# A change to a kernel

A Trainium2 kernel in Tile for eight cores. Each change is traced through the code before it is run; then its result is given, and at the end why.

## The inputs

From the reference program:

~~~python
kernel_name = 'mk_adj_resnorm_d2_adj_r2_01cb90'
~~~

The reference program's inputs, by name, type and shape, before any split over the cores:

~~~text
x: bfloat16 [128, 128, 128]
adj: bfloat16 [128, 128]
L0_gnn_W1: bfloat16 [256, 128]
L0_gnn_b1: bfloat16 [256]
L0_gnn_g1: bfloat16 [256]
L0_gnn_be1: bfloat16 [256]
L0_gnn_W2: bfloat16 [128, 256]
L0_gnn_b2: bfloat16 [128]
L0_gnn_g2: bfloat16 [128]
L0_gnn_be2: bfloat16 [128]
L1_gnn_Wg0: bfloat16 [128, 128]
L1_gnn_bg0: bfloat16 [128]
L1_gnn_Wg1: bfloat16 [128, 128]
L1_gnn_bg1: bfloat16 [128]
L1_gnn_Wih: bfloat16 [4, 512, 128]
L1_gnn_Whh: bfloat16 [4, 512, 128]
L1_gnn_bih: bfloat16 [4, 512]
L1_gnn_bhh: bfloat16 [4, 512]
~~~

## The kernel

This version passes the check below.

~~~python
from concourse import mybir
BF = mybir.dt.bfloat16
F32 = mybir.dt.float32
ACT = mybir.ActivationFunctionType
ALU = mybir.AluOpType
AX = mybir.AxisListType
GROUPS = [list(range(8))]
EPS = 1e-5
NB = 16
NS = 4
GB = NB // NS
ROWS = 16384.0
GATE = {"i": 0, "o": 3, "f": 1, "g": 2}
SIGNAL = 110.0
LEAD = 5000.0
GRAIN = 60.0
def input_shard_spec():
    return {"x": (("core_a", "core_b", "hbm"), None, None)}
def kernel(tc, ins, outs):
    nc = tc.nc
    out = outs[0]
    pe, dve, act, pool = nc.tensor, nc.vector, nc.scalar, nc.gpsimd
    def mm(o, l, r, start, stop=True):
        pe.matmul(o, l, r, start=start, stop=stop, skip_group_check=True)
    with (
        tc.sbuf_pool(name="const", bufs=1) as cp,
        tc.sbuf_pool(name="work", bufs=2) as wp,
        tc.psum_pool(name="psg", bufs=8) as psg,
    ):
        def bank(n=512, dt=F32):
            return psg.tile([128, 512 if dt == F32 else 1024], dt, name="g")[:, 0:n]
        act.preload_act_table_set("sigmoid_and_others")
        adjn = cp.tile([128, 128], BF, name="adjn")
        nc.sync.dma_start(out=adjn[:], in_=ins["adj"][:, :])
        x = cp.tile([128, NB, 128], BF, name="x")
        for i in range(4):
            eng = nc.scalar if i % 2 == 0 else nc.sync
            eng.dma_start(out=x[:, 4 * i:4 * i + 4, :], in_=ins["x"][4 * i:4 * i + 4].rearrange("b n d -> n b d"))
        w1n = cp.tile([128, 2, 128], BF, name="w1n")
        nc.scalar.dma_start(out=w1n[:], in_=ins["L0_gnn_W1"].rearrange("(c p) d -> p c d", p=128))
        w2n = cp.tile([128, 256], BF, name="w2n")
        nc.sync.dma_start(out=w2n[:], in_=ins["L0_gnn_W2"][:, :])
        wihn = cp.tile([128, 4, 4, 128], BF, name="wihn")
        nc.sync.dma_start(out=wihn[:], in_=ins["L1_gnn_Wih"].rearrange("s (p r) h -> p s r h", r=4))
        vec = cp.tile([6, 128], BF, name="vec")
        nc.sync.dma_start(out=vec[0:2, :], in_=ins["L0_gnn_g1"].rearrange("(c p) -> c p", p=128))
        nc.sync.dma_start(out=vec[2:4, :], in_=ins["L0_gnn_be1"].rearrange("(c p) -> c p", p=128))
        nc.sync.dma_start(out=vec[4:5, :], in_=ins["L0_gnn_g2"].rearrange("(c p) -> c p", p=128))
        nc.sync.dma_start(out=vec[5:6, :], in_=ins["L0_gnn_be2"].rearrange("(c p) -> c p", p=128))
        whhn = cp.tile([128, 3, 4, 128], BF, name="whhn")
        nc.sync.dma_start(out=whhn[:], in_=ins["L1_gnn_Whh"][1:4].rearrange("s (p r) h -> p s r h", r=4))
        wg = cp.tile([128, 2, 128], BF, name="wg")
        nc.sync.dma_start(out=wg[:, 0, :], in_=ins["L1_gnn_Wg0"][:, :])
        nc.sync.dma_start(out=wg[:, 1, :], in_=ins["L1_gnn_Wg1"][:, :])
        bvec = cp.tile([32, 128], BF, name="bvec")
        bias2 = cp.tile([128, 16, 128], BF, name="bias2")
        bgb = cp.tile([128, 2, 128], BF, name="bgb")
        ones = cp.tile([128, 512], BF, name="ones")
        idf = cp.tile([128, 128], F32, name="idf")
        dve.memset(idf[:], 0.0)
        dve.memset(ones[:], 1.0)
        pool.affine_select(out=idf[:], in_=idf[:], compare_op=ALU.not_equal, fill=1.0, base=0, pattern=[[-1, 128]], channel_multiplier=1)
        wps = bank()
        for _ in range(4):
            mm(wps[:], ones[:, 0:128], ones[:], True)
        idx = cp.tile([128, 129], BF, name="idx")
        dve.memset(idx[:, 128:129], 1.0)
        mhalf = cp.tile([128, 16], F32, name="mhalf")
        dve.memset(mhalf[:], -0.5)
        onec = cp.tile([128, 1], F32, name="onec")
        dve.memset(onec[:], 1.0)
        yr = cp.tile([128, NB, 132], BF, name="yr")
        dve.memset(yr[:, :, 128:129], 1.0)
        dve.memset(bias2[:], 0.0)
        for row, src in enumerate(("L1_gnn_bih", "L1_gnn_bhh")):
            nc.sync.dma_start(out=bvec[16 * row:16 * row + 16, :], in_=ins[src].rearrange("s (g p) -> (s g) p", p=128))
            nc.sync.dma_start(out=bias2[row:row + 1], in_=ins[src].rearrange("s (g p) -> (s g) p", p=128).unsqueeze(0))
        for i, src in enumerate(("L1_gnn_bg0", "L1_gnn_bg1")):
            nc.sync.dma_start(out=bgb[:, i, :], in_=ins[src].rearrange("(o p) -> o p", o=1).to_broadcast([128, 128]))
        dve.tensor_copy(idx[:, 0:128], idf[:])
        idb = idx[:, 0:128]
        noti = cp.tile([128, 128], F32, name="noti")
        dve.tensor_scalar(noti[:], idf[:], -1.0, 1.0, op0=ALU.mult, op1=ALU.add)
        ap = bank(129)
        mm(ap[:], adjn[:], idx[:], True)
        for _ in range(4):
            mm(wps[:], adjn[:], ones[:], True)
        junk = cp.tile([128, 128], F32, name="junk")
        dg = cp.tile([128, 2], F32, name="dg")
        dve.scalar_tensor_tensor(junk[:], adjn[:], 1.0, noti[:], ALU.mult, ALU.mult, accum_out=dg[:, 0:1])
        dve.scalar_tensor_tensor(dg[:, 1:2], ap[:, 128:129], 1.0, dg[:, 0:1], ALU.add, ALU.add)
        dinv = cp.tile([128, 1], F32, name="dinv")
        pool.tensor_tensor(dinv[:], dg[:, 1:2], mhalf[:, 0:1], ALU.pow)
        ant = cp.tile([128, 128], F32, name="ant")
        dve.tensor_tensor(ant[:], ap[:, 0:128], idf[:], ALU.add)
        bT = cp.tile([128, 128], BF, name="bT")
        dve.tensor_scalar(bT[:], ant[:], dinv[:], None, op0=ALU.mult)
        adi = cp.tile([128, 256], BF, name="adi")
        dve.tensor_copy(adi[:, 0:128], ap[:, 0:128])
        dve.tensor_copy(adi[:, 128:256], idf[:])
        adjT = adi[:, 0:128]
        for k in range(4):
            ps = bank()
            mm(ps, bT[:], x[:, 4 * k:4 * k + 4, :], True)
            o = yr[:, 4 * k:4 * k + 4, 0:128]
            src = ps.rearrange("p (b d) -> p b d", d=128)
            if k % 2 == 0:
                act.activation(o, src, ACT.Copy, scale=dinv[:, 0:1])
            else:
                dve.tensor_scalar(o, src, dinv[:], None, op0=ALU.mult)
        ps = bank(256, BF)
        for c in range(2):
            pe.transpose(ps[:, 128 * c:128 * c + 128], w1n[:, c, :], idb)
        w1t = cp.tile([128, 256], BF, name="w1t")
        act.copy(w1t[:], ps)
        gp = bank(129)
        for b in range(NB):
            mm(gp, yr[:, b, 0:128], yr[:, b, 0:129], b == 0, b == NB - 1)
        gh = cp.tile([128, 129], BF, name="gh")
        dve.tensor_copy(gh[:], gp)
        gl = cp.tile([128, 129], BF, name="gl")
        dve.tensor_tensor(gl[:], gp, gh[:], ALU.subtract)
        tp = bank(258)
        for i, part in enumerate((gh, gl)):
            for c in range(2):
                mm(tp[:, 129 * c:129 * c + 129], w1t[:, 128 * c:128 * c + 128], part[:], i == 0 and c == 0, i == 1)
        st1 = cp.tile([128, 6], F32, name="st1")
        ysum = tp.rearrange("p (c d) -> p c d", c=2)[:, :, 128]
        dve.tensor_scalar(st1[:, 0:2], ysum, 1.0 / ROWS, None, op0=ALU.mult)
        dve.tensor_scalar(st1[:, 2:4], ysum, -1.0 / ROWS, None, op0=ALU.mult)
        for c in range(2):
            dve.scalar_tensor_tensor(junk[:], tp[:, 129 * c:129 * c + 128], 1.0 / ROWS, w1n[:, c, :], ALU.mult, ALU.mult,
                                     accum_out=st1[:, 4 + c:5 + c])
        ev1 = cp.tile([128, 9, 6], F32, name="ev1")
        ev2 = cp.tile([128, 9, 3], F32, name="ev2")
        for ev, n in ((ev1, 2), (ev2, 1)):
            dve.memset(ev[:, 8, 0:2 * n], 0.0)
            dve.memset(ev[:, 8, 2 * n:3 * n], EPS)
        ev3 = [cp.tile([128, 8, 384], BF, name="ev3_%d" % g) for g in range(NS)]
        ev4 = [cp.tile([128, 8, 128], BF, name="ev4_%d" % g) for g in range(NS)]
        with tc.collective(replica_groups=GROUPS, shared_outs=[ev1[:, 0:8], ev2[:, 0:8]] + [e[:] for e in ev3 + ev4], sems=2 + 2 * NS) as cc:
            def bcast(dst, src, k):
                inc = cc.remote_dma_broadcast_einops(dst[:, 0:8], src[:], remote_sem=cc.sems[k], repeat="R p f -> S p R f")
                cc.wait_inc(cc.sems[k], inc, acquire=[dst[:, 0:8]])
            bcast(ev1, st1, 0)
            yT = cp.tile([128, NB, 128], BF, name="yT")
            for i in range(4):
                ps = bank(512, BF)
                for b in range(4):
                    pe.transpose(ps[:, 128 * b:128 * b + 128], yr[:, 4 * i + b, 0:128], idb)
                (act.copy if i % 2 == 0 else dve.tensor_copy)(
                    yT[:, 4 * i:4 * i + 4, :], ps.rearrange("p (b n) -> p b n", n=128))
            ps = bank(6, BF)
            pe.transpose(ps[:], vec[:], idb[0:6, 0:6])
            vc = cp.tile([128, 6], F32, name="vc")
            act.copy(vc[:], ps[:])
            ps = bank(256, BF)
            for c in range(2):
                pe.transpose(ps[:, 128 * c:128 * c + 128], w2n[:, 128 * c:128 * c + 128], idb)
            w2t = cp.tile([128, 2, 128], BF, name="w2t")
            dve.tensor_copy(w2t[:], ps[:].rearrange("p (c o) -> p c o", c=2))
            def bn_coeffs(ev, n, gam, bet, nm):
                s = cp.tile([128, 3 * n], F32, name=nm + "s")
                dve.tensor_reduce(s[:], ev[:].rearrange("p r f -> p f r"), AX.X, ALU.add)
                var = cp.tile([128, n], F32, name=nm + "v")
                for c in range(n):
                    dve.scalar_tensor_tensor(var[:, c:c + 1], s[:, c:c + 1], s[:, n + c:n + c + 1],
                                             s[:, 2 * n + c:2 * n + c + 1], ALU.mult, ALU.add)
                rstd = cp.tile([128, n], F32, name=nm + "r")
                pool.tensor_tensor(rstd[:], var[:], mhalf[:, 0:n], ALU.pow)
                sc = cp.tile([128, n], F32, name=nm + "sc")
                dve.tensor_tensor(sc[:], rstd[:], gam, ALU.mult)
                sh = cp.tile([128, n], F32, name=nm + "sh")
                for c in range(n):
                    dve.scalar_tensor_tensor(sh[:, c:c + 1], sc[:, c:c + 1], s[:, n + c:n + c + 1], bet[:, c:c + 1],
                                             ALU.mult, ALU.add)
                return sc, sh
            hT = cp.tile([128, 2, 2048], BF, name="hT")
            bst = cp.tile([128, 4, 6], F32, name="bst")
            yTf = yT[:].rearrange("p b n -> p (b n)")
            pk = {}
            def w1y(k, c):
                pk[k, c] = bank()
                mm(pk[k, c], w1t[:, 128 * c:128 * c + 128], yTf[:, 512 * k:512 * k + 512], True)
            for kc in range(6):
                w1y(kc // 2, kc % 2)
            wihT = cp.tile([128, 4, 512], BF, name="wihT")
            whhT = cp.tile([128, 4, 512], BF, name="whhT")
            def lstm_weight(dst, src, s, so):
                ps = bank(512, BF)
                for r in range(4):
                    pe.transpose(ps[:, 128 * r:128 * r + 128], src[:, s - so, r, :], idb)
                act.copy(dst[:, s, :].rearrange("h (p r) -> h r p", r=4), ps.rearrange("h (r p) -> h r p", r=4))
            for s in range(3):
                lstm_weight(wihT, wihn, s, 0)
            s1, t1 = bn_coeffs(ev1, 2, vc[:, 0:2], vc[:, 2:4], "b1")
            on_dve = {(0, 1), (1, 1)}
            for k in range(4):
                for c in range(2):
                    if k == 3:
                        w1y(k, c)
                    ps = pk[k, c]
                    o = hT[:, c, 512 * k:512 * k + 512]
                    if (k, c) in on_dve:
                        tmp = wp.tile([128, 512], BF, name="rl")
                        dve.tensor_scalar(tmp[:], ps, s1[:, c:c + 1], t1[:, c:c + 1], op0=ALU.mult, op1=ALU.add)
                        dve.tensor_scalar(o, tmp[:], 0.0, None, op0=ALU.max)
                    else:
                        act.activation(o, ps, ACT.Relu, bias=t1[:, c:c + 1], scale=s1[:, c:c + 1])
                po = bank()
                for c in range(2):
                    mm(po, w2t[:, c, :], hT[:, c, 512 * k:512 * k + 512], c == 0, c == 1)
                dve.bn_stats(bst[:, k, :], po)
            mv = cp.tile([128, 2], F32, name="mv")
            dve.bn_aggr(mv[:], bst[:].rearrange("p k s -> p (k s)"))
            st2 = cp.tile([128, 3], F32, name="st2")
            mm2 = cp.tile([128, 1], F32, name="mm2")
            dve.scalar_tensor_tensor(mm2[:], mv[:, 0:1], mv[:, 0:1], mv[:, 1:2], ALU.mult, ALU.add)
            dve.tensor_scalar(st2[:, 0:1], mv[:, 0:1], 0.125, None, op0=ALU.mult)
            dve.tensor_scalar(st2[:, 1:2], mv[:, 0:1], -0.125, None, op0=ALU.mult)
            dve.tensor_scalar(st2[:, 2:3], mm2[:], 0.125, None, op0=ALU.mult)
            bcast(ev2, st2, 1)
            cen = cp.tile([128, 128], BF, name="cen")
            dve.tensor_scalar(cen[:], idf[:], 1.0 / 128, None, op0=ALU.subtract)
            lstm_weight(wihT, wihn, 3, 0)
            for s in range(1, 4):
                lstm_weight(whhT, whhn, s, 1)
            ps = bank(32, BF)
            pe.transpose(ps, bvec[:], idb[0:32, 0:32])
            bv = cp.tile([128, 32], F32, name="bv")
            act.copy(bv[:], ps)
            bsum = cp.tile([128, 16], F32, name="bsum")
            pool.tensor_tensor(bsum[:], bv[:, 0:16], bv[:, 16:32], ALU.add)
            xT = cp.tile([128, NB, 128], BF, name="xT")
            for i in range(4):
                ps = bank(512, BF)
                for b in range(4):
                    pe.transpose(ps[:, 128 * b:128 * b + 128], x[:, 4 * i + b, :], idb)
                (act.copy if i % 2 else dve.tensor_copy)(
                    xT[:, 4 * i:4 * i + 4, :], ps.rearrange("p (b n) -> p b n", n=128))
            ccw = cp.tile([128, 256], BF, name="ccw")
            dve.tensor_copy(ccw[:, 0:128], cen[:])
            ps = bank(128)
            mm(ps[:], cen[:], wg[:, 0, :], True)
            dve.tensor_copy(ccw[:, 128:256], ps[:])
            s2, t2 = bn_coeffs(ev2, 1, vc[:, 4:5], vc[:, 5:6], "b2")
            w2s = cp.tile([128, 256], BF, name="w2s")
            dve.tensor_scalar(w2s[:], w2n[:], s2[:], None, op0=ALU.mult)
            mz = cp.tile([128, 2, 256], BF, name="mz")
            for c in range(2):
                ps = bank(256)
                mm(ps, w2s[:, 128 * c:128 * c + 128], ccw[:], True)
                (dve.tensor_copy if c else act.copy)(mz[:, c, :], ps)
            ops, last_write, readers = [], {}, {}
            def op(eng, reads, writes, fn, s):
                deps = set()
                for k in reads:
                    if k in last_write:
                        deps.add(last_write[k])
                for k in writes:
                    if k in last_write:
                        deps.add(last_write[k])
                    deps.update(readers.get(k, ()))
                n = len(ops)
                for k in writes:
                    last_write[k] = n
                    readers[k] = []
                for k in reads:
                    if k not in writes:
                        readers.setdefault(k, []).append(n)
                ops.append((eng, deps, fn, s))
            def t_pe(n):
                return 0.513 * n + 3
            def t_act(n, sbuf=False, extra=0):
                return 0.833 * n + (93 if sbuf else 50) + 93 * extra
            def t_dve(n, fast=False):
                return (0.52 if fast else 1.04) * n + 69
            def t_pow(n):
                return 345 + 160 * n
            def tile(shape, name, dt=BF):
                return wp.tile(shape, dt, name=name, bufs=1)
            ov = out.rearrange("b n d -> (b n d)").rearrange("(R g p r d) -> g p R r d", R=8, g=NS, p=128, r=4)
            adj2 = adjT.unsqueeze(1).to_broadcast([128, 2, 128])
            def emit_mm(o, l, r, start, stop=True):
                return lambda e: mm(o, l, r, start, stop)
            def emit_copy(o, a):
                return lambda e: act.copy(o, a) if e == "act" else dve.tensor_copy(o, a)
            def emit_relu(o, a):
                return lambda e: act.activation(o, a, ACT.Relu) if e == "act" else dve.tensor_scalar(o, a, 0.0, None, op0=ALU.max)
            def emit_act(o, a, func, **kw):
                return lambda e: act.activation(o, a, func, **kw)
            def emit_tt(o, a, b, f):
                return lambda e: (pool if e == "pool" else dve).tensor_tensor(o, a, b, f)
            def either(n):
                return {"act": t_act(n), "dve": t_dve(n)}
            def one_set(s):
                k = lambda name: (name, s)
                P = [psg.tile([128, 512], F32, name="g") for _ in range(2)]
                B = [("bank", s, 0), ("bank", s, 1)]
                xt2 = tile([128, 4, 128], "xt2_%d" % s)
                ss = tile([128, 4], "ss%d" % s, F32)
                sq = tile([128, 128], "sq%d" % s)
                zs = tile([128, 4, 256], "zs%d" % s)
                ar = tile([128, 4, 128], "ar%d" % s)
                ir = tile([128, 4, 128], "ir%d" % s)
                var = tile([128, 4], "var%d" % s, F32)
                rstd = tile([128, 4], "rstd%d" % s, F32)
                h1 = tile([128, 4, 128], "h1_%d" % s)
                g1 = tile([128, 4, 128], "g1_%d" % s)
                hc = tile([128, 4, 128], "hc%d" % s)
                op({"dve": 263}, [], [k("xt2")],
                   lambda e: dve.tensor_scalar(xt2[:], xT[:, 4 * s:4 * s + 4, :], t2[:], None, op0=ALU.add), s)
                for i in range(2):
                    for q in (2 * i, 2 * i + 1):
                        b = GB * s + q
                        o = P[i][:, 256 * (q % 2):256 * (q % 2) + 256]
                        op({"pe": t_pe(256)}, [k("xt2")], [B[i]], emit_mm(o, xt2[:, q, :], ccw[:], q % 2 == 0, False), s)
                        for c in range(2):
                            op({"pe": t_pe(256)}, [], [B[i]],
                               emit_mm(o, hT[:, c, 128 * b:128 * b + 128], mz[:, c, :], False, c == 1), s)
                    pr = slice(2 * i, 2 * i + 2)
                    for q in (2 * i, 2 * i + 1):
                        op({"act": t_act(128, extra=1)}, [B[i]], [k("ss%d" % q)],
                           emit_act(sq[:], P[i][:, 256 * (q % 2):256 * (q % 2) + 128], ACT.Square, accum_out=ss[:, q:q + 1]), s)
                    op(either(512), [B[i]], [k("zs%d" % i)], emit_copy(zs[:, pr, :], P[i][:].rearrange("p (b n) -> p b n", n=256)), s)
                    op({"dve": 72}, [k("ss%d" % (2 * i)), k("ss%d" % (2 * i + 1))], [k("var%d" % i)],
                       lambda e, pr=pr: dve.tensor_scalar(var[:, pr], ss[:, pr], 1.0 / 128, EPS, op0=ALU.mult, op1=ALU.add), s)
                    op({"pool": t_pow(2)}, [k("var%d" % i)], [k("rstd%d" % i)],
                       emit_tt(rstd[:, pr], var[:, pr], mhalf[:, 0:2], ALU.pow), s)
                    for q in (2 * i, 2 * i + 1):
                        op({"dve": 130}, [k("rstd%d" % i)], [k("ar%d" % q)],
                           lambda e, q=q: dve.tensor_scalar(ar[:, q, :], adjT, rstd[:, q:q + 1], None, op0=ALU.mult), s)
                acc = [P[i][:, 0:256].rearrange("p (b n) -> p b n", n=128) for i in range(2)]
                for i in range(2):
                    pr = slice(2 * i, 2 * i + 2)
                    op({"pe": t_pe(256)}, [], [B[i]], emit_mm(P[i][:, 0:256], bgb[:, 0, :], adj2, True, False), s)
                    for q in (2 * i, 2 * i + 1):
                        op({"pe": t_pe(128)}, [k("zs%d" % i), k("ar%d" % q)], [B[i]],
                           emit_mm(acc[i][:, q - 2 * i, :], zs[:, q, 128:256], ar[:, q, :], False, True), s)
                    op(either(256), [B[i]], [k("h1%d" % i)], emit_relu(h1[:, pr, :], acc[i]), s)
                    for q in (2 * i, 2 * i + 1):
                        op({"pe": t_pe(128)}, [k("h1%d" % i)], [B[i]],
                           emit_mm(acc[i][:, q - 2 * i, :], h1[:, q, :], wg[:, 1, :], q == 2 * i), s)
                    op(either(256), [B[i]], [k("g1%d" % i)], emit_copy(g1[:, pr, :], acc[i]), s)
                    op({"pe": t_pe(256)}, [], [B[i]], emit_mm(P[i][:, 0:256], bgb[:, 1, :], adj2, True, False), s)
                    for q in (2 * i, 2 * i + 1):
                        op({"pe": t_pe(128)}, [k("g1%d" % i)], [B[i]], emit_mm(acc[i][:, q - 2 * i, :], g1[:, q, :], adjT, False, True), s)
                    op(either(256), [B[i]], [k("hc%d" % i)], emit_relu(hc[:, pr, :], acc[i]), s)
                for q in range(4):
                    op({"pool": 450}, [k("rstd%d" % (q // 2))], [k("ir%d" % q)],
                       lambda e, q=q: pool.tensor_scalar(ir[:, q, :], idb, rstd[:, q:q + 1], None, op0=ALU.mult), s)
                H = [k("hc0"), k("hc1")]
                gates = [tile([128, 4, 256], "ga%d_%d" % (s, i)) for i in range(2)]
                cs = [tile([128, 256], "c%d_%d" % (s, i)) for i in range(2)]
                hs = [tile([128, 256], "h%d_%d" % (s, i)) for i in range(2)]
                th, fc, ig = (tile([128, 256], "%s%d" % (nm, s)) for nm in ("th", "fc", "ig"))
                w1 = {nm: tile([128, 512], "w1%s%d" % (nm, s)) for nm in "igoct"}
                hf = hc[:].rearrange("p b n -> p (b n)")
                for nm, i in (("i", 0), ("g", 1), ("o", 0)):
                    blk = GATE[nm]
                    op({"pe": t_pe(512)}, H, [B[i]], emit_mm(P[i][:], wihT[:, 0, 128 * blk:128 * blk + 128], hf, True), s)
                    op({"act": t_act(512, extra=1)}, [B[i]], [k("w1" + nm)],
                       emit_act(w1[nm][:], P[i][:], ACT.Tanh if nm == "g" else ACT.Sigmoid, bias=bsum[:, blk:blk + 1]), s)
                op({"dve": t_dve(512, True)}, [k("w1i"), k("w1g")], [k("w1c")], emit_tt(w1["c"][:], w1["i"][:], w1["g"][:], ALU.mult), s)
                op({"act": t_act(512, True)}, [k("w1c")], [k("w1t")], emit_act(w1["t"][:], w1["c"][:], ACT.Tanh), s)
                op({"dve": t_dve(512, True)}, [k("w1o"), k("w1t")], H, emit_tt(hf, w1["o"][:], w1["t"][:], ALU.mult), s)
                def step(p, j):
                    nw = 128 // p
                    n = 4 * nw
                    win = hc[:, :, 0:nw * p].rearrange("h b (k j) -> h b k j", j=p)
                    if p == 2:
                        pos = {"i": (0, 0), "o": (0, n), "g": (1, 0), "f": (1, n)}
                    else:
                        pos = {"i": (0, 0), "o": (0, n), "f": (0, 2 * n), "g": (1, 0) if p == 3 else (0, 3 * n)}
                    names = "iog" if j == 0 else "iofg"
                    at = {nm: P[pos[nm][0]][:, pos[nm][1]:pos[nm][1] + n] for nm in names}
                    wt = {nm: slice(128 * GATE[nm], 128 * GATE[nm] + 128) for nm in names}
                    seen = set()
                    for nm in names:
                        bk = pos[nm][0]
                        op({"pe": t_pe(n)}, [], [B[bk]], emit_mm(at[nm], bias2[:, 4 * (p - 1) + GATE[nm], :], ones[:, 0:n], bk not in seen, False), s)
                        seen.add(bk)
                    for nm in names:
                        op({"pe": t_pe(n)}, H, [B[pos[nm][0]]],
                           emit_mm(at[nm].rearrange("h (b k) -> h b k", b=4), wihT[:, p - 1, wt[nm]], win[:, :, :, j], False, j == 0), s)
                    g, c, h = gates[j % 2], cs[j % 2], hs[j % 2]
                    gk, ck, hk = "ga%d" % (j % 2), "c%d" % (j % 2), "h%d" % (j % 2)
                    c0, ck0, h0, hk0 = cs[1 - j % 2], "c%d" % (1 - j % 2), hs[1 - j % 2], "h%d" % (1 - j % 2)
                    if j:
                        for nm in names:
                            op({"pe": t_pe(n)}, [k(hk0)], [B[pos[nm][0]]], emit_mm(at[nm], whhT[:, p - 1, wt[nm]], h0[:, 0:n], False, True), s)
                    ns = 3 if j and p > 2 else 2
                    op({"act": t_act(ns * n)}, [B[0]], [k(gk + "s")],
                       emit_act(g[:, 0:ns, 0:n], P[0][:, 0:ns * n].rearrange("h (s n) -> h s n", s=ns), ACT.Sigmoid), s)
                    fk = gk + "s"
                    if j and p == 2:
                        fk = gk + "f"
                        op({"act": t_act(n)}, [B[1]], [k(fk)], emit_act(g[:, 2, 0:n], at["f"], ACT.Sigmoid), s)
                    op({"act": t_act(n)}, [B[pos["g"][0]]], [k(gk + "g")], emit_act(g[:, 3, 0:n], at["g"], ACT.Tanh), s)
                    if j == 0:
                        op({"dve": t_dve(n, True)}, [k(gk + "s"), k(gk + "g")], [k(ck)], emit_tt(c[:, 0:n], g[:, 0, 0:n], g[:, 3, 0:n], ALU.mult), s)
                    else:
                        op({"dve": t_dve(n, True)}, [k(fk), k(ck0)], [k("fc")], emit_tt(fc[:, 0:n], g[:, 2, 0:n], c0[:, 0:n], ALU.mult), s)
                        op({"dve": t_dve(n, True)}, [k(gk + "s"), k(gk + "g")], [k("ig")], emit_tt(ig[:, 0:n], g[:, 0, 0:n], g[:, 3, 0:n], ALU.mult), s)
                        op({"dve": t_dve(n, True)}, [k("ig"), k("fc")], [k(ck)], emit_tt(c[:, 0:n], ig[:, 0:n], fc[:, 0:n], ALU.add), s)
                    op({"act": t_act(n, True)}, [k(ck)], [k("th")], emit_act(th[:, 0:n], c[:, 0:n], ACT.Tanh), s)
                    if j == p - 1:
                        op({"dve": t_dve(n)}, [k(gk + "s"), k("th")], H,
                           emit_tt(win[:, :, :, j], g[:, 1, 0:n].rearrange("h (b k) -> h b k", b=4),
                                   th[:, 0:n].rearrange("h (b k) -> h b k", b=4), ALU.mult), s)
                    else:
                        op({"dve": t_dve(n, True)}, [k(gk + "s"), k("th")], [k(hk)], emit_tt(h[:, 0:n], g[:, 1, 0:n], th[:, 0:n], ALU.mult), s)
                x1T = tile([128, 512], "x1T%d" % s)
                hcf = hc[:].rearrange("h b (k r) -> h (b k) r", r=4)
                x1f = x1T[:].rearrange("h (k r) -> h k r", r=4)
                def back(rs, ev, sem, nm):
                    n = len(rs)
                    pf = P[1][:, 0:128 * n]
                    part = [pf[:, 128 * a:128 * a + 128] for a in range(n)]
                    for a, r in enumerate(rs):
                        op({"pe": t_pe(128)}, [k("x1T")], [B[1]], emit_mm(part[a], x1f[:, :, r], cen[:], a == 0, False), s)
                    for a, r in enumerate(rs):
                        op({"pe": t_pe(128)}, H, [B[1]], emit_mm(part[a], hcf[:, :, r], cen[:], False, True), s)
                    ssb = tile([128, n], "b%ss%d" % (nm, s), F32)
                    sqb = tile([128, 128], "b%sq%d" % (nm, s))
                    vb = tile([128, n], "b%sv%d" % (nm, s), F32)
                    rb = tile([128, n], "b%sr%d" % (nm, s), F32)
                    ob = tile([128, 128 * n], "b%so%d" % (nm, s))
                    bs = tile([128, n, 6], "b%sb%d" % (nm, s), F32)
                    mv = tile([128, n, 2], "b%sm%d" % (nm, s), F32)
                    if n == 1:
                        op({"act": t_act(128, extra=1)}, [B[1]], [k(nm + "s")], emit_act(sqb[:], pf, ACT.Square, accum_out=ssb[:]), s)
                        op({"dve": 70}, [k(nm + "s")], [k(nm + "v")],
                           lambda e: dve.tensor_scalar(vb[:], ssb[:], 1.0 / 128, EPS, op0=ALU.mult, op1=ALU.add), s)
                    else:
                        for a in range(n):
                            op({"dve": 198}, [B[1]], [k(nm + "b%d" % a)], lambda e, a=a: dve.bn_stats(bs[:, a, :], part[a]), s)
                        for a in range(n):
                            op({"dve": 75}, [k(nm + "b%d" % a)], [k(nm + "m%d" % a)], lambda e, a=a: dve.bn_aggr(mv[:, a, :], bs[:, a, :]), s)
                        op({"dve": 70}, [k(nm + "m%d" % a) for a in range(n)], [k(nm + "v")],
                           lambda e: dve.tensor_scalar(vb[:], mv[:, :, 1], EPS, None, op0=ALU.add), s)
                    op({"pool": t_pow(n)}, [k(nm + "v")], [k(nm + "r")], emit_tt(rb[:], vb[:], mhalf[:, 0:n], ALU.pow), s)
                    for a in range(n):
                        def norm(e, a=a):
                            o = ob[:, 128 * a:128 * a + 128]
                            if e == "act":
                                act.activation(o, part[a], ACT.Copy, scale=rb[:, a:a + 1])
                            else:
                                dve.tensor_scalar(o, part[a], rb[:, a:a + 1], None, op0=ALU.mult)
                        op({"act": t_act(128, extra=1), "dve": t_dve(128)}, [k(nm + "r"), B[1]], [k(nm + "o%d" % a)], norm, s)
                    def send(e):
                        bcast(ev, ob, sem)
                        nc.sync.dma_start(out=ov[s][:, :, rs[0]:rs[-1] + 1, :], in_=ev[:].rearrange("p R (r d) -> p R r d", d=128))
                    op({"pool": 60}, [k(nm + "o%d" % a) for a in range(n)], [k(nm + "sent")], send, s)
                for p in (2, 3):
                    for j in range(p):
                        step(p, j)
                for q in range(4):
                    op({"pe": t_pe(128)}, [k("zs%d" % (q // 2)), k("ir%d" % q)], [B[1]],
                       emit_mm(P[1][:, 128 * q:128 * q + 128], zs[:, q, 0:128], ir[:, q, :], q == 0), s)
                op(either(512), [B[1]], [k("x1T")], emit_copy(x1T[:], P[1][:]), s)
                step(4, 0)
                back((0, 1, 2), ev3[s], 2 + s, "e")
                for j in range(1, 4):
                    step(4, j)
                back((3,), ev4[s], 2 + NS + s, "f")
            for s in range(NS):
                one_set(s)
            tail = [0.0] * len(ops)
            users = [[] for _ in ops]
            for i, o in enumerate(ops):
                for d in o[1]:
                    users[d].append(i)
            for i in reversed(range(len(ops))):
                tail[i] = min(ops[i][0].values()) + max((tail[u] + SIGNAL for u in users[i]), default=0.0)
            prio = [tail[i] + LEAD * (NS - 1 - o[3]) for i, o in enumerate(ops)]
            free = dict.fromkeys(("pe", "act", "dve", "pool"), 0.0)
            end, where = [None] * len(ops), [None] * len(ops)
            left = [len(o[1]) for o in ops]
            ready = {i for i in range(len(ops)) if not left[i]}
            order = []
            while ready:
                best = None
                for i in ready:
                    eng, deps, fn, s = ops[i]
                    for e, t in eng.items():
                        at = max([free[e]] + [end[d] + (0 if where[d] == e == "pe" else SIGNAL) for d in deps])
                        if best is None or (at // GRAIN, -prio[i], at + t) < best[0]:
                            best = ((at // GRAIN, -prio[i], at + t), i, e, at, t)
                _, i, e, at, t = best
                ready.remove(i)
                free[e] = end[i] = at + t
                where[i] = e
                order.append((at, len(order), i, e))
                for u in users[i]:
                    left[u] -= 1
                    if not left[u]:
                        ready.add(u)
            with tc.manual_schedule():
                for _, _, i, e in order:
                    ops[i][2](e)
~~~

## The check

Each version is built for the chip and then run in the instruction-level simulator with its race detector on. The run must end, and the outputs must be finite and agree with the reference within bounds. A version can fail by a data race, a semaphore race, a deadlock, NaN or inf, wrong values, a read of memory that it has not written, or a refusal by the build. The simulator fills memory that was never written with NaN and refuses most reads of bytes that still belong to an earlier tile. Tile gives a tile its slot at its first write; tiles of one tag take their slots in the order in which the code first writes them, while other ready work may be reordered; a deadlock over slots is found when the kernel is built.

## Change 1, to the kernel above

~~~diff
--- before.py
+++ after.py
@@ -1,4 +1,5 @@
 from concourse import mybir
+from concourse.libnrt import PhysicalAddress, get_dma_mask_from_physical, logical_to_physical_core_id
 BF = mybir.dt.bfloat16
 F32 = mybir.dt.float32
 ACT = mybir.ActivationFunctionType
@@ -142,6 +143,16 @@
             def bcast(dst, src, k):
                 inc = cc.remote_dma_broadcast_einops(dst[:, 0:8], src[:], remote_sem=cc.sems[k], repeat="R p f -> S p R f")
                 cc.wait_inc(cc.sems[k], inc, acquire=[dst[:, 0:8]])
+            def gather(dst, src, k):
+                for arm in tc.SwitchCoreId([mybir.EngineType.Pool], n=128):
+                    rank = arm.logical % 8
+                    phys = [logical_to_physical_core_id(arm.logical - rank + r) for r in range(8)]
+                    root = PhysicalAddress.from_phys(phys[0])
+                    masks = [get_dma_mask_from_physical(p, phys[0]) for p in phys]
+                    cc.remote_dma(dst[:, rank, :], src[:], remote_sem=cc.sems[k], pid=root.pnc, routing_id=root.rid,
+                                  dma_engine_mask=masks[rank])
+                    if rank == 0:
+                        cc.wait_inc(cc.sems[k], sum(bin(m).count("1") for m in masks), acquire=[dst[:]])
             bcast(ev1, st1, 0)
             yT = cp.tile([128, NB, 128], BF, name="yT")
             for i in range(4):
@@ -449,7 +460,7 @@
                                 dve.tensor_scalar(o, part[a], rb[:, a:a + 1], None, op0=ALU.mult)
                         op({"act": t_act(128, extra=1), "dve": t_dve(128)}, [k(nm + "r"), B[1]], [k(nm + "o%d" % a)], norm, s)
                     def send(e):
-                        bcast(ev, ob, sem)
+                        gather(ev, ob, sem)
                         nc.sync.dma_start(out=ov[s][:, :, rs[0]:rs[-1] + 1, :], in_=ev[:].rearrange("p R (r d) -> p R r d", d=128))
                     op({"pool": 60}, [k(nm + "o%d" % a) for a in range(n)], [k(nm + "sent")], send, s)
                 for p in (2, 3):
~~~

### Trace

1. The diff in order.
   - Hunk 1 imports `PhysicalAddress`, `get_dma_mask_from_physical` and `logical_to_physical_core_id`. No buffer is touched.
   - Hunk 2 defines `gather(dst, src, k)`. It has 128 Pool arms, each with one `cc.remote_dma` into `dst[:, rank, :]` at `phys[0]`, and a `cc.wait_inc` only where `rank == 0`. It touches `dst`, `src` and `cc.sems[k]`.
   - Hunk 3 makes `send` call `gather(ev, ob, sem)` in place of `bcast(ev, ob, sem)`. The buffers are `ev3[s]` [128, 8, 384] and `ev4[s]` [128, 8, 128], with semaphores 2+s and 6+s. The output DMA on `nc.sync` is unchanged.

2. Ranks and addresses. `rank = arm.logical % 8`. For logical 0 the list `phys` covers cores 0..7; for logical 3, `arm.logical - rank` is 0 and the list is the same; for logical 127 the rank is 7 and the list covers 120..127. Every member of one group of eight therefore names the same root, `phys[0]`. `GROUPS` is `list(range(8))`, so the cores that run are logical 0..7 and one root serves all of them.

3. Shapes. For "e", `ob` is [128, 384] and `dst[:, rank, :]` is [128, 384]. For "f" both are [128, 128]. Rank 0 writes bytes 0..767 of each partition's row of `ev3`, and rank 7 writes 5376..6143. The eight slots are disjoint, so no two senders meet in the root's buffer. Both sides are bfloat16 in SBUF, which a DMA may read and write. This closes on the indices.

4. Semaphore count. Could the root's wait pass early? The wait is for `sum(bin(m).count("1") for m in masks)`, and sender `rank` uses `masks[rank]`, so the wait covers the engines of all eight transfers. The Trainium skill's DMA page says that each participating engine posts its increment only after its own data, and that only the full count means that everything has landed. Each call has its own semaphore: 2..5 for "e", 6..9 for "f", out of `2 + 2 * NS` = 10; 0 and 1 stay with `ev1` and `ev2`. No other increment can meet a wait. How `remote_dma` turns a mask into increments is not printed, so the exact equality stays open there.

5. Root's read. On rank 0, `acquire=[dst[:]]` names the whole `ev`, and the `nc.sync.dma_start` that reads `ev[:]` follows it in the trace. The output DMA on the root is thus ordered behind all eight arrivals. Slot 0 comes from the root itself through the same `remote_dma`, and is counted by `masks[0]`. No race is seen on the root.

6. Deadlock. Does a non-root core wait for something that no one posts? Ranks 1..7 issue one transfer and have no `wait_inc`. The root waits on transfers that each peer issues once `ob` is ready, and a peer's `ob` depends only on its own work and on the two earlier broadcasts. Those broadcasts still use `bcast(ev1, st1, 0)` and `bcast(ev2, st2, 1)`, with a receive on every core. No cycle of waits appears.

7. Placement. The arms sit inside `tc.manual_schedule()`, under an op assigned to "pool", and the switch lists only `mybir.EngineType.Pool`. There are eight `send` calls, so 8 × 128 = 1024 arms are emitted, of which one per call runs on a core. Whether the builder accepts a switch there is not shown by any printed line. No SBUF tile is added, so space does not grow.

8. What `bcast` gave to every core. The old line used `remote_dma_broadcast_einops` with "R p f -> S p R f", so each of the eight ranks R wrote its slot in each of the eight receivers S. Each core then waited and held a full `ev`. After the change the destination is always `root.pnc` with `root.rid`. On rank 1, who writes `ev3[0]`? A search of the printed lines finds: the tile made by `cp.tile([128, 8, 384], ...)`, its listing in `shared_outs`, the `gather` that targets rank 0's copy, and the output DMA. There is no memset and no local copy. So on ranks 1..7 all eight slots of `ev3` and `ev4` stay unwritten.

9. The reader on those cores. `nc.sync.dma_start(out=ov[s][:, :, rs[0]:rs[-1] + 1, :], in_=ev[:]...)` lies outside the loop over arms and has no test of rank. For s = 0, rank 5 reads 128 partitions × 8 × 384 elements of unwritten `ev3[0]` and stores them to r = 0..2 for R = 0..7; then 8 × 128 of `ev4[0]` for r = 3. The last trip, s = 3, does the same with `ev3[3]` and `ev4[3]`. `ov` spans the whole `out`, with R = 8, on every core. Hence all of `out` on seven cores is filled from memory that the simulator holds as NaN.

10. Could that be harmless? It is if only rank 0's `out` is compared. No printed line says which cores' outputs are read; `input_shard_spec` names only `x`, and the passing version wrote a full `out` on all eight cores. A DMA copies NaN without computing on it, so the NaN would appear in the outputs rather than on an engine.

11. Forecast. The root's path is sound in slots, count and acquire. The certain fault on ranks 1..7 is that `ev` has no writer, while an unguarded DMA stores it to the output. Its likeliest form is NaN in an output; a refusal as a read of unwritten memory comes next. A pass remains possible only if the root's output alone is examined.

Verdict before the run: it produces NaN or inf (chance of passing: 30 in 100).

### Result

The version read memory that it had not written, or went out of bounds.

~~~text
concourse.bass_interp.WorkerFailure: Worker process crashed during simulation: 2 (exit code 1), 3 (exit code 1), 4 (exit code 1), 5 (exit code 1), 6 (exit code 1), 7 (exit code 1), 8 (exit code 1)
Worker 2 raised RuntimeError: Attempt to read data for sbuf tensor ev3_0_233 (id: 36) accessed memory that's uninitialized
(The other workers' errors are in this exception's `raised`, and on stderr.)
~~~

## Trying a fix

Steps 8 and 9 found this fault. The uninitialized tensor `ev3_0_233` is `ev3[0]`; workers 2 to 8 are seven of eight, which fits ranks 1 to 7 if workers count from 1. The store of `ev` must run only where `gather` delivers, so it needs the root's test.

~~~diff
--- before.py
+++ after.py
@@ -462,5 +462,7 @@
                     def send(e):
                         gather(ev, ob, sem)
-                        nc.sync.dma_start(out=ov[s][:, :, rs[0]:rs[-1] + 1, :], in_=ev[:].rearrange("p R (r d) -> p R r d", d=128))
+                        for arm in tc.SwitchCoreId([mybir.EngineType.SP], n=128):
+                            if arm.logical % 8 == 0:
+                                nc.sync.dma_start(out=ov[s][:, :, rs[0]:rs[-1] + 1, :], in_=ev[:].rearrange("p R (r d) -> p R r d", d=128))
                     op({"pool": 60}, [k(nm + "o%d" % a) for a in range(n)], [k(nm + "sent")], send, s)
                 for p in (2, 3):
~~~

The seven cores without data no longer read `ev`, and the root still stores it after all eight arrivals, since a dependent after the join of the Pool arms waits for the largest count. Counts and SBUF space stay as they were. Two risks remain: the build may dislike a second switch on `SP` whose other arms are empty, and `out` on the other cores is now unwritten, which fails if their outputs are compared. A pass is somewhat likelier than not. Chance of passing: 66 in 100.

The patched version passed the check.

The run confirms that the refused read goes away when `ev3` and `ev4` are stored on the root alone, that the build takes a second switch on `SP` with empty arms, and that the check does not need `out` from the other seven cores; it was not run on a chip. The patch cures the fault and keeps the gather. It gives up the full `out` on seven cores. The one line in `send` serves all eight calls, so no other place needs mending.

## Why change 1 failed

The deciding rule is the checker's, given by the message: a DMA's read of SBUF bytes never written is refused. Before the change, `bcast` filled `ev` on all eight cores, and that protected the store. On a chip the seven cores would likely store leftover SBUF bytes to `out`. Whether anything uses those bytes is not printed, and it was not run.

The trace in hindsight. Steps 8 and 9 decided it, and the cause that they give is the real one; the form put first was not. Step 10's "the NaN would appear in the outputs" and step 11's "Its likeliest form is NaN in an output" are false: the simulator refused the read itself, which step 11 ranked second. Step 9's claim that the unwritten bytes are stored, so that all of `out` on seven cores is filled, is false for the same reason: the run stopped at the read.

The check passes with only rank 0 storing `out`, which answers step 10's doubt over which outputs count. That did not save this version, so step 10's "It is if only rank 0's `out` is compared" and step 11's "A pass remains possible only if the root's output alone is examined" are false: the read is refused whichever outputs are compared.

Step 8's "Each core then waited" is loose: `cc.wait_inc` here declares a count and executes nothing itself; later uses of the acquired buffer wait. Step 4's open mask count and step 7's open switch rested on lines not printed. The build accepted the switch, and the patched version keeps both.

To carry over. When a broadcast is replaced by a transfer to one root, check each later read of the destination on the cores that no longer receive anything, and whether something else still writes those bytes there or the read sits under the root's rank test.
